# A change to a kernel

A Trainium2 kernel in raw Bass. Each change is traced through the code before it is run; then its result is given, and at the end why.

## The inputs

From the reference program:

~~~python
kernel_name = 'mk_early_fusion_d1_tok_img256_r4_c775e1'
~~~

The reference program's inputs, by name, type and shape:

~~~text
x: float32 [16, 1, 96, 96]
txt: float32 [16, 128, 64]
L0_tok_conv_w: float32 [4, 1, 2, 2]
L0_tok_conv_b: float32 [4]
L0_tok_wq: float32 [64, 64]
L0_tok_bq: float32 [64]
L0_tok_wk: float32 [64, 64]
L0_tok_bk: float32 [64]
L0_tok_wv: float32 [64, 64]
L0_tok_bv: float32 [64]
L0_tok_wo: float32 [64, 64]
L0_tok_bo: float32 [64]
L0_attn_base_phases: float32 [2048, 64]
L0_attn_Wk1: float32 [64, 64]
L0_attn_bk1: float32 [64]
L0_attn_Wk2: float32 [64, 32]
L0_attn_bk2: float32 [32]
L0_attn_Wq1: float32 [64, 64]
L0_attn_bq1: float32 [64]
L0_attn_Wq2: float32 [64, 32]
L0_attn_bq2: float32 [32]
L0_attn_Wvc: float32 [64, 64]
L0_attn_bvc: float32 [64]
L0_attn_Wvp: float32 [64, 64]
L0_attn_bvp: float32 [64]
L0_attn_Wg1: float32 [64, 16]
L0_attn_bg1: float32 [16]
L0_attn_Wg2: float32 [16, 2]
L0_attn_bg2: float32 [2]
L0_attn_ln_g: float32 [64]
L0_attn_ln_b: float32 [64]
L0_attn_Wo: float32 [64, 64]
L0_attn_bo: float32 [64]
L0_ffn_Wg: float32 [64, 8]
L0_ffn_bg: float32 [8]
L0_ffn_W1: float32 [8, 64, 256]
L0_ffn_b1: float32 [8, 256]
L0_ffn_W2: float32 [8, 256, 64]
L0_ffn_b2: float32 [8, 64]
~~~

## The kernel

This version passes the check below. Parts that the changes do not touch are left out, as marked.

~~~python
from contextlib import ExitStack
import numpy as np
import concourse.bass as bass
from concourse import mybir
F32 = mybir.dt.float32
F32R = mybir.dt.float32r
ACT = mybir.ActivationFunctionType
ALU = mybir.AluOpType
AX = mybir.AxisListType
B, IMG, D, TXT = 16, 96, 64, 128
CH = 4
PATCH = (IMG // 2) ** 2 // D
SI = CH * PATCH
SC = SI // 2
L = SI + TXT
NP = B // 2
COLS = NP * L
NWIN = COLS // 128
GW = [3, 4, 4, 4, 2]
NG = len(GW)
GC = [128 * sum(GW[:g]) for g in range(NG)]
assert sum(GW) == NWIN
E, HID = 8, 256
MCH = [(m, min(128, L - m)) for m in range(0, L, 128)]
MOFF = [0, L, 2 * L - 128]
MEND = MOFF[2] + L - 256
EPS = 1e-5
WARM_UP = 10
LAST_PAIR = [(GC[g] + 128 * GW[g] - 1) // L for g in range(NG)]
LAST_GROUP = [sum(c < L * (b + 1) for c in GC) - 1 for b in range(NP)]
TWO_PI_1 = 6.28125
TWO_PI_2 = float(np.float32(np.round((2 * np.pi - TWO_PI_1) * 2 ** 22) / 2 ** 22))
TWO_PI_3 = float(np.float32(2 * np.pi - TWO_PI_1 - TWO_PI_2))
ROUND = 1.5 * 2.0 ** 23
PI32 = 3.1415925
COL = {}
# ... lines 37 to 40 left out
NCOL = sum(n for _, n in COL.values())
ROW = {}
for _name, _n in [("bvc", 64), ("bo", 64), ("bg1", 16), ("wg2", 32), ("bg2", 2), ("bg", 8), ("rank", 8)]:
    ROW[_name] = (sum(n for _, n in ROW.values()), _n)
NROW = sum(n for _, n in ROW.values())
SPL = {}
for _name, _n in [("kq1", 128), ("vc", 64), ("vp", 256), ("g1", 16), ("gate", 8)]:
    SPL[_name] = (sum(n for _, n in SPL.values()), _n)
NSPL = sum(n for _, n in SPL.values())
MEM_BANK = [2 + 2 * (b % 2) for b in range(NP)]
VAL_BANK = [0] * NP
REC_BANK = [1] * NP
OUT_BANK = [4, 5]
PAIR_AT = {
    "qkv": (0, 0), "scores": (1, 1), "exps": (1, 4.7), "probs_n": (2, 0.5), "probs_t": (2, 4.5),
    "mix": (3, 3), "tok_out": (4, 4), "hidden": (9, 8), "phases": (10, 7.5), "phase_abs": (11, 0.4),
    "content": (11, 8.5), "values": (15, 8.6), "streams": (16, 0.6),
    "memory": (18, 8), "recall": (20, 7.5),
}
LN1_AT = {
    "h0_t": (5, 2.5), "ln1_stats": (6, 0.2), "ln1_norm": (6, 8.7), "xn_t": (7, 2.7),
    "residual": (7, 6.5), "mix_gate": (8, 6.784), "gate_z": (8, 6.785), "gate_t": (9, 7.6),
    "gate_p": (10, 12.2),
}
FIRST_AT = {
    "combine": (-7, 7.682), "ln2_stats": (-7, 8.2), "ln2_norm": (-6, 9), "norm_s": (-4, 0.7),
    "attn_out": (-4, 8.41), "ln3_stats": (-4, 8.6), "ln3_norm": (-2, 0.7), "xn2_t": (-1, 0.7),
    "route": (-1, 4.204), "route_t": (0, 10.2), "weights_t": (1, 8.5),
}
LATER_AT = {
    "combine": (-10, 10.6), "ln2_stats": (-10, 12), "ln2_norm": (-8, 0.05), "norm_s": (-7, 5.5),
    "attn_out": (-7, 10.2), "ln3_stats": (-7, 12), "ln3_norm": (-6, 11.4), "xn2_t": (-4, 10.2),
    "route": (-4, 10.998), "route_t": (-2, 0.3), "weights_t": (-2, 10.1),
}
EXPERT_AT = {
    "expert": (0, 10), "expert_out": (1, 10.5),
}
TRIG_AT = [
    (18, 1), (18, 1.1), (19, 19.372), (19, 20), (20, 20), (21, 20), (22, 20.53), (23, 20),
]
EXPERTS = 28
LN1_SHIFT = [0, 0, 0, 0, 0]
SHIFT = [0, 1, 1, 1, 1]
WARM = [
    (10, 9.5, 2), (12, 9.5, 2), (13, 9.5, 2), (14, 9.5, 2), (15, 9.5, 2), (17, 9.5, 2), (27, 0.5, 4),
    (28, 10.05, 6),
]
def make_plan():
    plan = [(slot, order, "keep_warm", n) for slot, order, n in WARM]
    plan.append((12, 0.6, "bias_t", 0))
    for b in range(NP):
        plan += [(slot + b, order, stage, b) for stage, (slot, order) in PAIR_AT.items()]
    plan += [(slot, order, "trig", b) for b, (slot, order) in enumerate(TRIG_AT)]
    for g in range(NG):
        plan += [(slot + LAST_PAIR[g] + LN1_SHIFT[g], order, stage, g) for stage, (slot, order) in LN1_AT.items()]
        start = EXPERTS + E * g
        steps = FIRST_AT if g == 0 else LATER_AT
        plan += [(slot + start + SHIFT[g], order, stage, g) for stage, (slot, order) in steps.items()]
        for e in range(E):
            plan += [(slot + start + e, order, stage, E * g + e) for stage, (slot, order) in EXPERT_AT.items()]
        plan.append((start + E + 1, 10.7, "finish", g))
    return [(stage, i) for _, _, stage, i in sorted(plan)]
PLAN = make_plan()
def fusion_block(nc, x_a, x_b, cols_d, tokw_d, phase_d, rows_d, attw_d, spl_d, txt_d, const_d, w1_d,
                 w2_d, b2_d, sel_d, out):
    with ExitStack() as ctx:
        def sb(name, shape, dt=F32):
            return ctx.enter_context(nc.sbuf_tensor(name, shape, dt))
        def sem(name):
            return ctx.enter_context(nc.semaphore(name))
# ... lines 111 to 114 left out
        ident = sb("ident", [128, 128])
        mask = sb("mask", [128, MEND])
# ... lines 117 to 125 left out
        phase = sb("phase", [128, 2, L])
        turns = sb("turns", [128, L])
        turn_p = sb("turn_p", [128, 2, L])
        turn_n = sb("turn_n", [128, 2, L])
# ... lines 130 to 134 left out
        featf = flat[:, 1152:2304].rearrange("p (b s) -> p b s", b=NP)
        early = sb("early", [128, 2 * NP * SI])
        qs = early[:, 0:NP * SI].rearrange("p (b s) -> p b s", b=NP)
        ks = early[:, NP * SI:2 * NP * SI].rearrange("p (b s) -> p b s", b=NP)
# ... lines 139 to 143 left out
        probs_t = early_p[:, 8 * SI:].rearrange("p (n h s) -> p n h s", n=2, h=2)
        mem = early_p[:, 0:4 * MEND].rearrange("p (n h s) -> p n h s", n=2, h=2)
# ... lines 146 to 154 left out
        xt = sb("xt", [128, COLS])
# ... lines 156 to 164 left out
        trig = sb("trig", [128, 2, COLS])
        vc = sb("vc", [128, NP, 384])
# ... lines 167 to 183 left out
        dl = sb("dl", [128, NG, 8])
        tl = sb("tl", [128, NG, 8])
        wsp = sb("wsp", [128, 4, 16])
        wt = sb("wt", [16, 2, 512])
        scaled = vs[:, :, :].rearrange("p (n a) c -> p n (a c)", n=2)
        acc = sb("acc", [128, 2, 512])
        b2_col = sb("b2_col", [128, E])
        wide = sb("wide", [128, 2, E, 512])
        rows_of = [nc.dram_tensor(f"rows_of{g}", [16, 128 * GW[g]], F32, kind="Internal").ap() for g in range(NG)]
        ps = ctx.enter_context(nc.psum_tensor("ps", [128, 8, 512], F32))
        ld = {n: sem("ld_" + n) for n in ("pixa", "pixb", "cols", "tokw", "phase", "rows", "attw", "spl",
                                          "txt", "ident", "mask", "w1", "w2", "b2", "diag")}
        S = {n: sem(n) for n in (
            "conv", "qk_mm", "v_mm", "qk_sb", "v_sb", "score_mm", "rowmax", "exps", "rowinv", "pnorm",
            "pt_mm", "pt_v", "pt_a", "mix_mm", "mix_sb", "tok_mm", "h0_sb",
            "ht_mm", "h0t", "xt_mm", "xt_sb", "mg_mm", "mg_z", "mg_t", "mg_p", "res_bo", "res_1",
            "zeros", "hid_mm", "hid_sb", "vp_mm", "vp_used", "vc_mm", "vc_sb", "ph_mm", "ph_sb",
            "ph_abs", "trig_sb", "cum_sb", "pos_sb", "reduced", "base_abs", "base_trig", "base_n", "consts",
# ... lines 202 to 211 left out
        def col(name, i=0, lo=0, hi=128):
            c = COL[name][0] + i
            return cols[lo:hi, c:c + 1]
        def row(name):
            a, n = ROW[name]
            return rows[:, a:a + n]
        def spl_cols(name):
            a, n = SPL[name]
            return spl_d[:, a:a + n]
        def diag(tile):
            return tile[:, :, :].rearrange("p h d -> p (h d)")
        def blocks(ap, width=64):
            return ap.rearrange("p (k d) -> p k d", d=width)
        def spread(ap, n, width=64):
            return ap.unsqueeze(2).to_broadcast([128, n, width])
        def over(ap, n):
            return ap.unsqueeze(1).to_broadcast([128, n, ap.shape[-1]])
        def nb(g):
            return 2 * GW[g]
        def cut(g):
            return slice(GC[g], GC[g] + 128 * GW[g])
        def added(g, e):
            return (E - 1) * g + e
        def xt_steps(g):
            return [range(w, min(w + 2, GW[g])) for w in range(0, GW[g], 2)]
        XT_DONE = [sum(len(xt_steps(k)) for k in range(g + 1)) for g in range(NG)]
        NXT = XT_DONE[-1]
        BLK_BEFORE = [sum(nb(k) for k in range(g)) for g in range(NG)]
        block = ctx.enter_context(nc.Block())
        @block.sync
        def _(sp):
# ... lines 243 to 248 left out
            for h in range(2):
                r = slice(64 * h, 64 * h + 64)
                sp.dma_start(vp_w[r, :], spl_cols("vp")[r, 128 * h:128 * h + 128]).then_inc(ld["diag"], 16)
                sp.dma_start(vc_w[r, h, :], spl_cols("vc")[r, :]).then_inc(ld["diag"], 16)
                sp.dma_start(g1_w[r, h, :], spl_cols("g1")[r, :]).then_inc(ld["diag"], 16)
                sp.dma_start(gate_w[r, h, :], spl_cols("gate")[r, :]).then_inc(ld["diag"], 16)
            sp.dma_start(attw[:, :], attw_d).then_inc(ld["attw"], 16)
            sp.dma_start(mask[:, :], const_d[:, 128:]).then_inc(ld["mask"], 16)
            sp.dma_start(w1[:, :], w1_d).then_inc(ld["w1"], 16)
            sp.dma_start(w2[:, :, :], w2_d).then_inc(ld["w2"], 16)
            sp.dma_start(b2[:, :], b2_d[0:16, :]).then_inc(ld["b2"], 16)
            def spread_weights(g):
                n = 128 * GW[g]
                sp.wait_ge(S["wt_sb"], g + 1)
                sp.dma_start(rows_of[g], wt[:, g % 2, 0:n]).then_inc(S["rows_out"], 16)
                if g >= 2:
                    sp.wait_ge(S["scaled_sb"], E * (g - 1))
                sp.wait_ge(S["rows_out"], 16 * (g + 1))
                for q in range(E // 2):
                    for h in range(2):
                        src = rows_of[g][8 * h + 2 * q:8 * h + 2 * q + 2, :].unsqueeze(0).to_broadcast([64, 2, n])
                        sp.dma_start(wide[64 * h:64 * h + 64, g % 2, 2 * q:2 * q + 2, 0:n], src)\
                            .then_inc(wide_ld[q], 16)
# ... lines 272 to 282 left out
        def _(pool):
            steps = [0]
            def link(ins):
                steps[0] += 1
                ins.then_inc(S["pchain"], 1)
                pool.wait_ge(S["pchain"], steps[0])
            link(pool.memset(ones[:, :], 1.0))
            pool.memset(ones[:, L:L + 1], 0.0).then_inc(S["consts"], 1)
            link(pool.memset(minus_half[:, :], -0.5))
            link(pool.memset(vc_w[:, :, :], 0.0))
            link(pool.memset(g1_w[:, :, :], 0.0))
            pool.memset(gate_w[:, :, :], 0.0).then_inc(S["zeros"], 1)
            pool.wait_ge(S["base_trig"], 1)
            pool.tensor_tensor(turn_n[:, :, :], turn_p[:, :, :], over(phase[:, 1, :], 2), ALU.mult)\
                .then_inc(S["base_n"], 1)
            pool.wait_ge(S["base_n"], 1)
            def root(kind, g):
                pool.wait_ge(var_ok[kind], g + 1)
                pool.tensor_tensor(rstd[:, kind, g % 2, 0:nb(g)], vare[:, kind, g % 2, 0:nb(g)],
                                   minus_half[:, 0:nb(g)], ALU.pow).then_inc(rstd_ok[kind], 1)
            for stage, i in PLAN:
                if stage == "ln1_stats":
                    root(0, i)
                elif stage == "residual":
                    pool.wait_ge(ld["rows"], 16)
                    pool.wait_ge(xn_ok[0], i + 1)
                    pool.tensor_tensor(blocks(res[:, cut(i)]), blocks(res[:, cut(i)]),
                                       over(row("bo"), nb(i)), ALU.add).then_inc(S["res_bo"], 1)
                    pool.wait_ge(S["res_bo"], i + 1)
                    pool.tensor_tensor(res[:, cut(i)], res[:, cut(i)], xn[:, i % 2, 0:128 * GW[i]],
                                       ALU.add).then_inc(S["res_1"], 1)
# ... lines 314 to 330 left out
        def _(act):
# ... lines 332 to 336 left out
            for v in range(2):
                act.wait_ge(ld["pixa" if v == 0 else "pixb"], 16)
                for c in range(CH):
                    act.activation(feat[:, 4 * v:4 * v + 4, c, :], pix[:, v, 0, :].rearrange("p (b s) -> p b s", b=4),
                                   ACT.Identity, scale=col("conv_w", 4 * c), bias=col("conv_b", c))\
                        .then_inc(S["tap0"], 1)
                if v == 0:
                    act.wait_ge(S["reduced"], 1)
                    act.activation(turn_p[:, 1, :], phase[:, 0, :], ACT.Sin)
                    act.activation(turns[:, :], phase[:, 0, :], ACT.Abs).then_inc(S["base_abs"], 1)
                    act.wait_ge(S["base_abs"], 1)
                    act.activation(turn_p[:, 0, :], turns[:, :], ACT.Sin, scale=-1.0, bias=col("half_pi"))\
                        .then_inc(S["base_trig"], 1)
            for stage, i in PLAN:
                if stage == "qkv":
                    act.wait_ge(S["v_mm"], i + 1)
                    if i >= 4:
                        act.wait_ge(S["mix_mm"], i - 3)
                    act.activation(vs[0:SC, i % 4, :], ps[0:SC, 1, 0:256], ACT.Copy).then_inc(S["v_sb"], 1)
                elif stage == "exps":
                    act.wait_ge(S["rowmax"], i + 1)
                    for k in range(4):
                        ins = act.activation(probs[0:SC, i % 2, k, :],
                                             ps[0:SC, 2 + 2 * (i % 2) + k // 2, SI * (k % 2):SI * (k % 2) + SI],
                                             ACT.Exp, bias=negmax[0:SC, i % 2, k:k + 1],
                                             accum_out=rsum[0:SC, i % 2, k:k + 1])
                    ins.then_inc(S["exps"], 1)
                elif stage == "probs_t":
                    act.wait_ge(S["pt_mm"], i + 1)
                    act.activation(probs_t[0:SC, i % 2, 1, :], ps[0:SC, 3 + 2 * (i % 2), 0:2 * SI], ACT.Copy)\
                        .then_inc(S["pt_a"], 1)
                elif stage == "mix":
                    act.wait_ge(S["mix_mm"], i + 1)
                    act.activation(mixed[:, i % 2, :], ps[:, 7, 0:SI], ACT.Identity, bias=col("bv"))\
                        .then_inc(S["mix_sb"], 1)
                elif stage == "tok_out":
                    act.wait_ge(S["tok_mm"], i + 1)
                    act.activation(h0s[:, i, 0:SI], ps[:, 6, 0:SI], ACT.Identity, bias=col("bo"))\
                        .then_inc(S["h0_sb"], 1)
# ... lines 376 to 425 left out
                elif stage == "weights_t":
                    act.wait_ge(S["wt_mm"], i + 1)
                    if i >= 2:
                        act.wait_ge(S["rows_out"], 16 * (i - 1))
                    act.activation(wt[:, i % 2, 0:128 * GW[i]], ps[0:16, 6, 0:128 * GW[i]], ACT.Copy)\
                        .then_inc(S["wt_sb"], 1)
                elif stage == "expert":
                    g = i // E
# ... lines 434 to 443 left out
        def _(dve):
            steps = [0]
            def link(ins):
                steps[0] += 1
                ins.then_inc(S["vchain"], 1)
                dve.wait_ge(S["vchain"], steps[0])
            dve.wait_ge(ld["phase"], 16)
            raw = phase[:, 0, :]
            link(dve.tensor_scalar(turns[:, :], raw, float(1 / (2 * np.pi)), ROUND, ALU.mult, ALU.add))
            link(dve.tensor_scalar(turns[:, :], turns[:, :], ROUND, None, ALU.subtract))
            for part in (TWO_PI_1, TWO_PI_2, TWO_PI_3):
                link(dve.scalar_tensor_tensor(out=raw, in0=turns[:, :], scalar=-part, in1=raw,
                                              op0=ALU.mult, op1=ALU.add))
            dve.tensor_scalar(raw, raw, PI32, -PI32, ALU.min, ALU.max).then_inc(S["reduced"], 1)
            dve.wait_ge(ld["cols"], 16)
            dve.wait_ge(ld["pixa"], 16)
            def conv_tap(v, tap):
                for c in range(CH):
                    if tap == 1:
                        dve.wait_ge(S["tap0"], 4 * v + c + 1)
                    else:
                        dve.wait_ge(S["conv"], 12 * v + 4 * (tap - 2) + c + 1)
                    o = feat[:, 4 * v:4 * v + 4, c, :]
                    dve.scalar_tensor_tensor(out=o, in0=pix[:, v, tap, :].rearrange("p (b s) -> p b s", b=4),
                                             scalar=col("conv_w", 4 * c + tap), in1=o, op0=ALU.mult, op1=ALU.add)\
                        .then_inc(S["conv"], 1)
            for tap in range(1, 4):
                conv_tap(0, tap)
            def mixer_weights():
                dve.wait_ge(ld["rows"], 16)
                wg2 = row("wg2").rearrange("p (a k) -> p a k", a=2)
                dve.tensor_tensor(gd[:, :], wg2[:, 0, :], wg2[:, 1, :], ALU.subtract)
                link(dve.tensor_tensor(gb[:, :], row("bg2")[:, 0:1], row("bg2")[:, 1:2], ALU.subtract))
# ... lines 477 to 494 left out
            def normalise(kind, g, dst):
                n = nb(g)
                dve.wait_ge(rstd_ok[kind], g + 1)
                dve.wait_ge(centred[kind], g + 1)
                return dve.tensor_tensor(blocks(dst[:, 0:64 * n]), blocks(dst[:, 0:64 * n]),
                                         spread(rstd[:, kind, g % 2, 0:n], n), ALU.mult)
            def pick(n, values, one_hot, best):
                link(dve.tensor_reduce(best, values, AX.X, ALU.max))
                link(dve.tensor_tensor(eq[:, 0:n, :], values, spread(best, n, 8), ALU.is_equal))
                link(dve.tensor_tensor(eq[:, 0:n, :], eq[:, 0:n, :], over(row("rank"), n), ALU.mult))
                link(dve.tensor_reduce(top[:, 3, 0:n], eq[:, 0:n, :], AX.X, ALU.max))
                link(dve.tensor_tensor(one_hot, eq[:, 0:n, :], spread(top[:, 3, 0:n], n, 8), ALU.is_equal))
            for stage, i in PLAN:
                if stage == "qkv":
                    dve.wait_ge(S["qk_mm"], i + 1)
                    dve.tensor_scalar(qs[:, i, :], ps[:, 0, 0:SI], col("bq"), float(D) ** -0.5, ALU.add, ALU.mult)
                    dve.tensor_scalar(ks[:, i, :], ps[:, 0, SI:2 * SI], col("bk"), None, ALU.add)\
                        .then_inc(S["qk_sb"], 1)
                    if i == 0:
                        mixer_weights()
                        dve.wait_ge(ld["pixb"], 16)
# ... lines 516 to 523 left out
                elif stage == "probs_n":
                    dve.wait_ge(S["exps"], i + 1)
                    dve.reciprocal(rinv[0:SC, i % 2, :], rsum[0:SC, i % 2, :]).then_inc(S["rowinv"], 1)
                    dve.wait_ge(S["rowinv"], i + 1)
                    dve.tensor_tensor(probs[0:SC, i % 2, :, :], probs[0:SC, i % 2, :, :],
                                      rinv[0:SC, i % 2, :].unsqueeze(2).to_broadcast([SC, 4, SI]), ALU.mult)\
                        .then_inc(S["pnorm"], 1)
                elif stage == "probs_t":
                    dve.wait_ge(S["pt_mm"], i + 1)
                    dve.tensor_copy(probs_t[0:SC, i % 2, 0, :], ps[0:SC, 2 + 2 * (i % 2), 0:2 * SI])\
                        .then_inc(S["pt_v"], 1)
                elif stage == "ln1_stats":
                    dve.wait_ge(S["h0t"], i + 1)
                    if i >= 2:
# ... lines 538 to 558 left out
                elif stage == "content":
                    dve.wait_ge(S["vc_mm"], i + 1)
                    if i == 0:
                        dve.wait_ge(ld["rows"], 16)
                    tail = MCH[2][1]
                    dve.tensor_tensor(blocks(vc[:, i, 0:256]), blocks(ps[:, 1, 0:256]), over(row("bvc"), 4), ALU.add)
                    dve.tensor_tensor(blocks(vc[0:tail, i, 256:384]), blocks(ps[0:tail, 1, 256:384]),
                                      row("bvc")[0:tail, :].unsqueeze(1).to_broadcast([tail, 2, 64]), ALU.add)\
                        .then_inc(S["vc_sb"], 1)
                elif stage == "streams":
                    dve.wait_ge(S["vp_mm"], i + 1)
                    if i == 0:
                        dve.wait_ge(S["base_trig"], 1)
                        dve.wait_ge(S["consts"], 1)
                        dve.wait_ge(S["score_mm"], NP)
# ... lines 574 to 587 left out
                elif stage == "memory":
                    dve.wait_ge(S["mem_mm"], i + 1)
                    if i == 0:
                        dve.wait_ge(ld["mask"], 16)
                        dve.wait_ge(S["mix_mm"], NP)
                    if i >= 2:
                        dve.wait_ge(S["rec_mm"], i - 1)
                    b0, full, tail = MEM_BANK[i], MOFF[2], MCH[2][1]
                    dve.tensor_tensor(mem[:, i % 2, :, 0:full], ps[:, b0:b0 + 2, 0:full],
                                      over(mask[:, 0:full], 2), ALU.mult)
                    dve.tensor_tensor(mem[0:tail, i % 2, :, full:MEND], ps[0:tail, b0:b0 + 2, full:MEND],
                                      mask[0:tail, full:MEND].unsqueeze(1).to_broadcast([tail, 2, tail]), ALU.mult)\
                        .then_inc(S["mem_sb"], 1)
                elif stage == "combine":
                    n = nb(i)
# ... lines 603 to 678 left out
        def _(pe):
            reader = {}
            def take(bank, read_out, count):
                if bank in reader:
                    pe.wait_ge(*reader[bank])
                reader[bank] = (S[read_out], count)
# ... lines 685 to 688 left out
            for stage, i in PLAN:
# ... lines 690 to 694 left out
                elif stage == "qkv":
                    if i == 0:
                        pe.wait_ge(ld["tokw"], 16)
                    pe.wait_ge(S["conv"], 12 if i < 4 else 24)
                    take(0, "qk_sb", i + 1)
                    pe.matmul(ps[:, 0, 0:SI], wq, featf[:, i, :], start=True, stop=True)
                    pe.matmul(ps[:, 0, SI:2 * SI], wk, featf[:, i, :], start=True, stop=True).then_inc(S["qk_mm"], 1)
                    take(1, "v_sb", i + 1)
                    for c in range(2):
                        ins = pe.matmul(ps[0:SC, 1, 128 * c:128 * c + 128], featf[:, i, SC * c:SC * c + SC], wv,
                                        start=True, stop=True)
                    ins.then_inc(S["v_mm"], 1)
                elif stage == "scores":
                    pe.wait_ge(S["qk_sb"], i + 1)
                    take(2 + 2 * (i % 2), "pt_v", i + 1)
                    take(3 + 2 * (i % 2), "pt_a", i + 1)
                    for c in range(2):
                        for h in range(2):
                            r = slice(64 * h, 64 * h + 64)
                            ins = pe.matmul(ps[0:SC, 2 + 2 * (i % 2) + h, SI * c:SI * c + SI],
                                            qs[r, i, SC * c:SC * c + SC], ks[r, i, :], start=True, stop=True)
                    ins.then_inc(S["score_mm"], 1)
                elif stage == "probs_t":
                    pe.wait_ge(S["pnorm"], i + 1)
                    if i == 0:
                        pe.wait_ge(ld["ident"], 16)
                    for h in range(2):
                        for c in range(2):
                            for t in range(2):
                                ins = pe.transpose(ps[0:SC, 2 + 2 * (i % 2) + h, SI * t + SC * c:SI * t + SC * c + SC],
                                                   probs[0:SC, i % 2, 2 * h + c, SC * t:SC * t + SC],
                                                   ident[0:SC, 0:SC])
                    ins.then_inc(S["pt_mm"], 1)
                elif stage == "mix":
                    pe.wait_ge(S["pt_v"], i + 1)
                    pe.wait_ge(S["pt_a"], i + 1)
                    pe.wait_ge(S["v_sb"], i + 1)
                    take(7, "mix_sb", i + 1)
                    for t in range(2):
# ... lines 734 to 791 left out
                elif stage == "content":
                    pe.wait_ge(S["xt_sb"], XT_DONE[LAST_GROUP[i]])
                    take(1, "vc_sb", i + 1)
                    for k, (m, size) in enumerate(MCH):
                        ins = pe.matmul(ps[0:size, 1, 128 * k:128 * k + 128], xt[:, L * i + m:L * i + m + size],
                                        diag(vc_w), start=True, stop=True)
                    ins.then_inc(S["vc_mm"], 1)
                elif stage == "phases":
# ... lines 800 to 810 left out
                elif stage == "memory":
                    pe.wait_ge(S["trig_sb"], i + 1)
                    take(MEM_BANK[i], "mem_sb", i + 1)
                    take(MEM_BANK[i] + 1, "mem_sb", i + 1)
                    for k, (m, size) in enumerate(MCH):
                        for h in range(2):
                            r = slice(64 * h, 64 * h + 64)
                            ins = pe.matmul(ps[0:size, MEM_BANK[i] + h, MOFF[k]:MOFF[k] + L - m],
                                            trig[r, 0, L * i + m:L * i + m + size], trig[r, 1, L * i + m:L * i + L],
                                            start=True, stop=True)
                    ins.then_inc(S["mem_mm"], 1)
                elif stage == "recall":
                    pe.wait_ge(S["mem_sb"], i + 1)
                    pe.wait_ge(S["vc_sb"], i + 1)
                    take(REC_BANK[i], "rec_sb", i + 1)
                    for k, (m, size) in enumerate(MCH):
                        for h in range(2):
                            o = 128 * k + 64 * h
                            ins = pe.matmul(ps[64 * h:64 * h + 64, REC_BANK[i], m:L], vc[0:size, i, o:o + 64],
                                            mem[0:size, i % 2, h, MOFF[k]:MOFF[k] + L - m],
                                            start=(k == 0), stop=(k == len(MCH) - 1))
                    ins.then_inc(S["rec_mm"], 1)
                elif stage == "combine":
                    pe.wait_ge(S["rec_sb"], LAST_PAIR[i] + 1)
                    pe.wait_ge(S["pos_sb"], LAST_PAIR[i] + 1)
                    take(6, "comb_sb", i + 1)
                    take(7, "comb_sb", i + 1)
# ... lines 838 to 864 left out
                elif stage == "weights_t":
                    pe.wait_ge(S["route_w"], i + 1)
                    take(6, "wt_sb", i + 1)
                    for w in range(GW[i]):
                        ins = pe.transpose(ps[0:16, 6, 128 * w:128 * w + 128], wsp[:, w, :], ident[:, :])
                    ins.then_inc(S["wt_mm"], 1)
                elif stage == "bias_t":
                    pe.wait_ge(ld["b2"], 16)
                    pe.wait_ge(ld["ident"], 16)
                    take(6, "b2_sb", 1)
                    pe.transpose(ps[:, 6, 0:16], b2[:, :], ident[0:16, 0:16]).then_inc(S["b2_mm"], 1)
                elif stage == "finish":
                    pe.wait_ge(S["acc_sb"], added(i, E - 1))
# ... lines 878 to 910 left out
def _stack(a):
    return np.concatenate([a, a], axis=0)
def _diagonal(a):
    out = np.zeros((128, 128), np.float32)
    out[0:64, 0:64] = a
    out[64:128, 64:128] = a
    return out
def kernel(**inputs):
# ... lines 919 to 928 left out
    col = {
        "conv_w": np.broadcast_to(tok["conv_w"].reshape(1, 16), (128, 16)),
        "conv_b": np.broadcast_to(tok["conv_b"].reshape(1, 4), (128, 4)),
        "bq": _stack(tok["bq"]), "bk": _stack(tok["bk"]), "bv": _stack(tok["bv"]), "bo": _stack(tok["bo"]),
        "kq1": np.concatenate([att["bk1"], att["bq1"]]),
        "k2": np.concatenate([att["bk2"]] * 4), "q2": np.concatenate([att["bq2"]] * 4),
# ... lines 935 to 939 left out
    row = {"bvc": att["bvc"], "bo": att["bo"], "bg1": att["bg1"], "wg2": att["Wg2"].T.reshape(-1),
           "bg2": att["bg2"], "bg": ffn["bg"], "rank": np.arange(8, 0, -1)}
# ... lines 942 to 945 left out
    mask = np.zeros((128, MEND), np.float32)
    for o, (m, size) in zip(MOFF, MCH):
# ... lines 948 to 956 left out
    phases = _stack(att["base_phases"][0:L].T)
# ... lines 958 to 977 left out
    args = [nc.dram_tensor(k, v.shape, F32, kind="ExternalInput").ap() for k, v in arrays.items()]
    out = nc.dram_tensor("out_0", (B * L, D), F32, kind="ExternalOutput").ap()
# ... lines 980 to 983 left out
~~~

## The check

Each version is built for the chip and then run in the instruction-level simulator with its race detector on. The run must end, and the outputs must be finite and agree with the reference within bounds. A version can fail by a data race, a semaphore race, a deadlock, NaN or inf, wrong values, a read of memory that it has not written, or a refusal by the build. The simulator fills memory that was never written with NaN and refuses most reads of bytes that still belong to an earlier tile.

## Change 1, to the kernel above

~~~diff
--- before.py
+++ after.py
@@ -22,8 +22,10 @@
 assert sum(GW) == NWIN
 E, HID = 8, 256
 MCH = [(m, min(128, L - m)) for m in range(0, L, 128)]
+CHUNK = [(0, 0), (128, 128), (L - 128, 256)]
 MOFF = [0, L, 2 * L - 128]
 MEND = MOFF[2] + L - 256
+TAIL = L - 256
 EPS = 1e-5
 WARM_UP = 10
 LAST_PAIR = [(GC[g] + 128 * GW[g] - 1) // L for g in range(NG)]
@@ -51,56 +53,38 @@
 VAL_BANK = [0] * NP
 REC_BANK = [1] * NP
 OUT_BANK = [4, 5]
-PAIR_AT = {
-    "qkv": (0, 0), "scores": (1, 1), "exps": (1, 4.7), "probs_n": (2, 0.5), "probs_t": (2, 4.5),
-    "mix": (3, 3), "tok_out": (4, 4), "hidden": (9, 8), "phases": (10, 7.5), "phase_abs": (11, 0.4),
-    "content": (11, 8.5), "values": (15, 8.6), "streams": (16, 0.6),
-    "memory": (18, 8), "recall": (20, 7.5),
-}
-LN1_AT = {
-    "h0_t": (5, 2.5), "ln1_stats": (6, 0.2), "ln1_norm": (6, 8.7), "xn_t": (7, 2.7),
-    "residual": (7, 6.5), "mix_gate": (8, 6.784), "gate_z": (8, 6.785), "gate_t": (9, 7.6),
-    "gate_p": (10, 12.2),
-}
-FIRST_AT = {
-    "combine": (-7, 7.682), "ln2_stats": (-7, 8.2), "ln2_norm": (-6, 9), "norm_s": (-4, 0.7),
-    "attn_out": (-4, 8.41), "ln3_stats": (-4, 8.6), "ln3_norm": (-2, 0.7), "xn2_t": (-1, 0.7),
-    "route": (-1, 4.204), "route_t": (0, 10.2), "weights_t": (1, 8.5),
-}
-LATER_AT = {
-    "combine": (-10, 10.6), "ln2_stats": (-10, 12), "ln2_norm": (-8, 0.05), "norm_s": (-7, 5.5),
-    "attn_out": (-7, 10.2), "ln3_stats": (-7, 12), "ln3_norm": (-6, 11.4), "xn2_t": (-4, 10.2),
-    "route": (-4, 10.998), "route_t": (-2, 0.3), "weights_t": (-2, 10.1),
-}
-EXPERT_AT = {
-    "expert": (0, 10), "expert_out": (1, 10.5),
-}
-TRIG_AT = [
-    (18, 1), (18, 1.1), (19, 19.372), (19, 20), (20, 20), (21, 20), (22, 20.53), (23, 20),
-]
-EXPERTS = 28
-LN1_SHIFT = [0, 0, 0, 0, 0]
-SHIFT = [0, 1, 1, 1, 1]
-WARM = [
-    (10, 9.5, 2), (12, 9.5, 2), (13, 9.5, 2), (14, 9.5, 2), (15, 9.5, 2), (17, 9.5, 2), (27, 0.5, 4),
-    (28, 10.05, 6),
-]
-def make_plan():
-    plan = [(slot, order, "keep_warm", n) for slot, order, n in WARM]
-    plan.append((12, 0.6, "bias_t", 0))
-    for b in range(NP):
-        plan += [(slot + b, order, stage, b) for stage, (slot, order) in PAIR_AT.items()]
-    plan += [(slot, order, "trig", b) for b, (slot, order) in enumerate(TRIG_AT)]
-    for g in range(NG):
-        plan += [(slot + LAST_PAIR[g] + LN1_SHIFT[g], order, stage, g) for stage, (slot, order) in LN1_AT.items()]
-        start = EXPERTS + E * g
-        steps = FIRST_AT if g == 0 else LATER_AT
-        plan += [(slot + start + SHIFT[g], order, stage, g) for stage, (slot, order) in steps.items()]
-        for e in range(E):
-            plan += [(slot + start + e, order, stage, E * g + e) for stage, (slot, order) in EXPERT_AT.items()]
-        plan.append((start + E + 1, 10.7, "finish", g))
-    return [(stage, i) for _, _, stage, i in sorted(plan)]
-PLAN = make_plan()
+ORDER = """
+qkv:0 qkv:1 scores:0 scores:1 exps:0 qkv:2 exps:1 probs_n:0 probs_n:1 probs_t:0 qkv:3 scores:2 probs_t:1 exps:2
+bias_t:0 exps:3 scores:3 probs_n:2 mix:0 qkv:4 probs_t:2 tok_out:0 mix:1 base:0 probs_n:3 qkv:5 tok_out:1
+probs_t:3 mix:2 scores:4 h0_t:0 exps:4 ln1_stats:0 mix:3 residual:0 tok_out:2 scores:5 qkv:6 tok_out:3 probs_n:4
+exps:5 qkv:7 h0_t:1 probs_t:4 ln1_norm:0 xn_t:0 probs_n:5 probs_t:5 ln1_stats:1 mix:4 scores:6 scores:7 gate_z:0
+mix_gate:0 exps:6 exps:7 probs_n:6 ln1_norm:1 content:0 mix:5 residual:1 tok_out:4 streams:0 probs_n:7 values:0
+xn_t:1 probs_t:6 ln1_stats:2 phase_abs:0 values:1 tok_out:5 mix:6 hidden:0 h0_t:2 probs_t:7 hidden:1 phases:0
+gate_t:0 hidden:2 streams:1 mix:7 ln1_norm:2 gate_p:0 tok_out:6 phases:1 phase_abs:1 tok_out:7 content:1
+mix_gate:1 residual:2 values:2 trig:0 gate_z:1 trig:1 memory:0 xn_t:2 gate_t:1 streams:2 phase_abs:2 content:2
+ln1_stats:3 phases:2 gate_z:2 hidden:3 phase_abs:3 residual:3 h0_t:3 ln1_norm:3 values:3 phases:3 hidden:4
+mix_gate:2 memory:1 memory:2 streams:3 trig:2 recall:0 xn_t:3 trig:3 recall:1 hidden:5 combine:0 phase_abs:4
+phases:4 recall:2 phases:5 h0_t:4 ln2_stats:0 gate_t:2 ln1_stats:4 values:4 ln2_norm:0 content:3 trig:4 memory:3
+memory:4 norm_s:0 phase_abs:5 content:4 attn_out:0 trig:5 hidden:6 gate_p:1 ln3_stats:0 ln1_norm:4 mix_gate:3
+gate_z:3 ln3_norm:0 recall:3 streams:4 phases:6 xn_t:4 content:5 hidden:7 memory:5 xn2_t:0 content:6 route:0
+expert:0 combine:1 route_t:0 expert:1 ln2_stats:1 phases:7 phase_abs:6 phase_abs:7 gate_z:4 ln2_norm:1 streams:5
+values:5 weights_t:0 recall:4 mix_gate:4 recall:5 expert_out:0 expert_out:1 norm_s:1 expert:2 attn_out:1
+ln3_stats:1 expert:3 gate_p:2 combine:2 trig:6 expert_out:2 trig:7 expert:4 ln3_norm:1 expert_out:3 xn2_t:1
+expert:5 ln2_stats:2 route:1 expert:6 expert_out:4 ln2_norm:2 route_t:1 expert_out:5 content:7 norm_s:2 memory:6
+attn_out:2 ln3_stats:2 expert:7 gate_p:3 gate_t:3 weights_t:1 expert_out:6 expert:8 memory:7 expert:9 ln3_norm:2
+expert_out:7 expert_out:8 gate_t:4 recall:6 xn2_t:2 values:6 recall:7 streams:6 expert_out:9 streams:7 expert:10
+finish:0 values:7 route:2 expert:11 expert_out:10 gate_p:4 expert:12 combine:3 residual:4 route_t:2 expert:13
+expert_out:11 expert_out:12 combine:4 ln2_stats:3 expert:14 ln2_norm:3 weights_t:2 expert_out:13 expert_out:14
+ln2_stats:4 ln2_norm:4 expert:15 norm_s:3 expert:16 expert_out:15 expert_out:16 expert:17 attn_out:3 ln3_stats:3
+norm_s:4 expert:18 expert_out:17 attn_out:4 ln3_norm:3 expert:19 expert_out:18 expert_out:19 expert:20 finish:1
+expert:21 expert_out:20 expert_out:21 ln3_stats:4 expert:22 xn2_t:3 expert:23 ln3_norm:4 route:3 route_t:3
+xn2_t:4 expert:24 expert_out:22 expert_out:23 weights_t:3 expert:25 finish:2 expert:26 expert_out:24
+expert_out:25 expert:27 expert_out:26 expert_out:27 expert:28 route:4 expert:29 expert_out:28 route_t:4
+expert:30 expert_out:29 expert:31 expert_out:30 weights_t:4 expert:32 expert_out:31 expert:33 expert_out:32
+expert:34 expert_out:33 expert:35 expert_out:34 expert:36 expert_out:35 expert:37 expert_out:36 expert:38
+expert_out:37 expert:39 expert_out:38 expert_out:39 finish:3 finish:4
+"""
+PLAN = [(name, int(i)) for name, i in (item.split(":") for item in ORDER.split())]
 def fusion_block(nc, x_a, x_b, cols_d, tokw_d, phase_d, rows_d, attw_d, spl_d, txt_d, const_d, w1_d,
                  w2_d, b2_d, sel_d, out):
     with ExitStack() as ctx:
@@ -184,7 +168,7 @@
         dl = sb("dl", [128, NG, 8])
         tl = sb("tl", [128, NG, 8])
         wsp = sb("wsp", [128, 4, 16])
-        wt = sb("wt", [16, 2, 512])
+        wt = sb("wt", [64, 2, 128])
         scaled = vs[:, :, :].rearrange("p (n a) c -> p n (a c)", n=2)
         acc = sb("acc", [128, 2, 512])
         b2_col = sb("b2_col", [128, E])
@@ -194,8 +178,8 @@
         ld = {n: sem("ld_" + n) for n in ("pixa", "pixb", "cols", "tokw", "phase", "rows", "attw", "spl",
                                           "txt", "ident", "mask", "w1", "w2", "b2", "diag")}
         S = {n: sem(n) for n in (
-            "conv", "qk_mm", "v_mm", "qk_sb", "v_sb", "score_mm", "rowmax", "exps", "rowinv", "pnorm",
-            "pt_mm", "pt_v", "pt_a", "mix_mm", "mix_sb", "tok_mm", "h0_sb",
+            "conv", "q_mm", "v_mm", "q_sb", "k_sb", "v_sb", "score_mm", "rowmax", "exps", "rowinv", "pnorm",
+            "pt_mm", "pt_sb", "mix_mm", "mix_sb", "tok_mm", "h0_sb",
             "ht_mm", "h0t", "xt_mm", "xt_sb", "mg_mm", "mg_z", "mg_t", "mg_p", "res_bo", "res_1",
             "zeros", "hid_mm", "hid_sb", "vp_mm", "vp_used", "vc_mm", "vc_sb", "ph_mm", "ph_sb",
             "ph_abs", "trig_sb", "cum_sb", "pos_sb", "reduced", "base_abs", "base_trig", "base_n", "consts",
@@ -253,17 +237,23 @@
                 sp.dma_start(g1_w[r, h, :], spl_cols("g1")[r, :]).then_inc(ld["diag"], 16)
                 sp.dma_start(gate_w[r, h, :], spl_cols("gate")[r, :]).then_inc(ld["diag"], 16)
             sp.dma_start(attw[:, :], attw_d).then_inc(ld["attw"], 16)
-            sp.dma_start(mask[:, :], const_d[:, 128:]).then_inc(ld["mask"], 16)
+            sp.dma_start(mask[:, 0:MOFF[2]], const_d[:, 128:128 + MOFF[2]]).then_inc(ld["mask"], 16)
+            sp.dma_start(mask[128 - TAIL:128, MOFF[2]:MEND], const_d[0:TAIL, 128 + MOFF[2]:128 + MEND])\
+                .then_inc(ld["mask"], 16)
+            sp.dma_start(mask[0:128 - TAIL, MOFF[2]:MEND], const_d[TAIL:128, 128 + MOFF[2]:128 + MEND])\
+                .then_inc(ld["mask"], 16)
             sp.dma_start(w1[:, :], w1_d).then_inc(ld["w1"], 16)
             sp.dma_start(w2[:, :, :], w2_d).then_inc(ld["w2"], 16)
             sp.dma_start(b2[:, :], b2_d[0:16, :]).then_inc(ld["b2"], 16)
             def spread_weights(g):
                 n = 128 * GW[g]
                 sp.wait_ge(S["wt_sb"], g + 1)
-                sp.dma_start(rows_of[g], wt[:, g % 2, 0:n]).then_inc(S["rows_out"], 16)
+                for w in range(GW[g]):
+                    sp.dma_start(rows_of[g][:, 128 * w:128 * w + 128], wt[16 * w:16 * w + 16, g % 2, :])\
+                        .then_inc(S["rows_out"], 16)
                 if g >= 2:
                     sp.wait_ge(S["scaled_sb"], E * (g - 1))
-                sp.wait_ge(S["rows_out"], 16 * (g + 1))
+                sp.wait_ge(S["rows_out"], 16 * sum(GW[:g + 1]))
                 for q in range(E // 2):
                     for h in range(2):
                         src = rows_of[g][8 * h + 2 * q:8 * h + 2 * q + 2, :].unsqueeze(0).to_broadcast([64, 2, n])
@@ -291,11 +281,8 @@
             link(pool.memset(minus_half[:, :], -0.5))
             link(pool.memset(vc_w[:, :, :], 0.0))
             link(pool.memset(g1_w[:, :, :], 0.0))
+            link(pool.memset(wsp[:, :, :], 0.0))
             pool.memset(gate_w[:, :, :], 0.0).then_inc(S["zeros"], 1)
-            pool.wait_ge(S["base_trig"], 1)
-            pool.tensor_tensor(turn_n[:, :, :], turn_p[:, :, :], over(phase[:, 1, :], 2), ALU.mult)\
-                .then_inc(S["base_n"], 1)
-            pool.wait_ge(S["base_n"], 1)
             def root(kind, g):
                 pool.wait_ge(var_ok[kind], g + 1)
                 pool.tensor_tensor(rstd[:, kind, g % 2, 0:nb(g)], vare[:, kind, g % 2, 0:nb(g)],
@@ -303,6 +290,11 @@
             for stage, i in PLAN:
                 if stage == "ln1_stats":
                     root(0, i)
+                elif stage == "base":
+                    pool.wait_ge(S["base_trig"], 1)
+                    pool.tensor_tensor(turn_n[:, :, :], turn_p[:, :, :], over(phase[:, 1, :], 2), ALU.mult)\
+                        .then_inc(S["base_n"], 1)
+                    pool.wait_ge(S["base_n"], 1)
                 elif stage == "residual":
                     pool.wait_ge(ld["rows"], 16)
                     pool.wait_ge(xn_ok[0], i + 1)
@@ -340,15 +332,17 @@
                     act.activation(feat[:, 4 * v:4 * v + 4, c, :], pix[:, v, 0, :].rearrange("p (b s) -> p b s", b=4),
                                    ACT.Identity, scale=col("conv_w", 4 * c), bias=col("conv_b", c))\
                         .then_inc(S["tap0"], 1)
-                if v == 0:
+            for stage, i in PLAN:
+                if stage == "base":
                     act.wait_ge(S["reduced"], 1)
                     act.activation(turn_p[:, 1, :], phase[:, 0, :], ACT.Sin)
                     act.activation(turns[:, :], phase[:, 0, :], ACT.Abs).then_inc(S["base_abs"], 1)
                     act.wait_ge(S["base_abs"], 1)
                     act.activation(turn_p[:, 0, :], turns[:, :], ACT.Sin, scale=-1.0, bias=col("half_pi"))\
                         .then_inc(S["base_trig"], 1)
-            for stage, i in PLAN:
-                if stage == "qkv":
+                elif stage == "qkv":
+                    act.wait_ge(S["v_mm"], i + 1)
+                    act.activation(ks[:, i, :], ps[:, 1, 256:256 + SI], ACT.Identity, bias=col("bk")).then_inc(S["k_sb"], 1)
                     act.wait_ge(S["v_mm"], i + 1)
                     if i >= 4:
                         act.wait_ge(S["mix_mm"], i - 3)
@@ -363,8 +357,9 @@
                     ins.then_inc(S["exps"], 1)
                 elif stage == "probs_t":
                     act.wait_ge(S["pt_mm"], i + 1)
-                    act.activation(probs_t[0:SC, i % 2, 1, :], ps[0:SC, 3 + 2 * (i % 2), 0:2 * SI], ACT.Copy)\
-                        .then_inc(S["pt_a"], 1)
+                    b0 = 2 + 2 * (i % 2)
+                    act.activation(probs_t[0:SC, i % 2, :, :], ps[0:SC, b0:b0 + 2, 0:2 * SI], ACT.Copy)\
+                        .then_inc(S["pt_sb"], 1)
                 elif stage == "mix":
                     act.wait_ge(S["mix_mm"], i + 1)
                     act.activation(mixed[:, i % 2, :], ps[:, 7, 0:SI], ACT.Identity, bias=col("bv"))\
@@ -426,8 +421,8 @@
                 elif stage == "weights_t":
                     act.wait_ge(S["wt_mm"], i + 1)
                     if i >= 2:
-                        act.wait_ge(S["rows_out"], 16 * (i - 1))
-                    act.activation(wt[:, i % 2, 0:128 * GW[i]], ps[0:16, 6, 0:128 * GW[i]], ACT.Copy)\
+                        act.wait_ge(S["rows_out"], 16 * sum(GW[:i - 1]))
+                    act.activation(wt[:, i % 2, :], ps[0:64, 6, 0:128], ACT.Copy)\
                         .then_inc(S["wt_sb"], 1)
                 elif stage == "expert":
                     g = i // E
@@ -447,14 +442,6 @@
                 steps[0] += 1
                 ins.then_inc(S["vchain"], 1)
                 dve.wait_ge(S["vchain"], steps[0])
-            dve.wait_ge(ld["phase"], 16)
-            raw = phase[:, 0, :]
-            link(dve.tensor_scalar(turns[:, :], raw, float(1 / (2 * np.pi)), ROUND, ALU.mult, ALU.add))
-            link(dve.tensor_scalar(turns[:, :], turns[:, :], ROUND, None, ALU.subtract))
-            for part in (TWO_PI_1, TWO_PI_2, TWO_PI_3):
-                link(dve.scalar_tensor_tensor(out=raw, in0=turns[:, :], scalar=-part, in1=raw,
-                                              op0=ALU.mult, op1=ALU.add))
-            dve.tensor_scalar(raw, raw, PI32, -PI32, ALU.min, ALU.max).then_inc(S["reduced"], 1)
             dve.wait_ge(ld["cols"], 16)
             dve.wait_ge(ld["pixa"], 16)
             def conv_tap(v, tap):
@@ -505,11 +492,19 @@
                 link(dve.tensor_reduce(top[:, 3, 0:n], eq[:, 0:n, :], AX.X, ALU.max))
                 link(dve.tensor_tensor(one_hot, eq[:, 0:n, :], spread(top[:, 3, 0:n], n, 8), ALU.is_equal))
             for stage, i in PLAN:
-                if stage == "qkv":
-                    dve.wait_ge(S["qk_mm"], i + 1)
-                    dve.tensor_scalar(qs[:, i, :], ps[:, 0, 0:SI], col("bq"), float(D) ** -0.5, ALU.add, ALU.mult)
-                    dve.tensor_scalar(ks[:, i, :], ps[:, 0, SI:2 * SI], col("bk"), None, ALU.add)\
-                        .then_inc(S["qk_sb"], 1)
+                if stage == "base":
+                    dve.wait_ge(ld["phase"], 16)
+                    raw = phase[:, 0, :]
+                    link(dve.tensor_scalar(turns[:, :], raw, float(1 / (2 * np.pi)), ROUND, ALU.mult, ALU.add))
+                    link(dve.tensor_scalar(turns[:, :], turns[:, :], ROUND, None, ALU.subtract))
+                    for part in (TWO_PI_1, TWO_PI_2, TWO_PI_3):
+                        link(dve.scalar_tensor_tensor(out=raw, in0=turns[:, :], scalar=-part, in1=raw,
+                                                      op0=ALU.mult, op1=ALU.add))
+                    dve.tensor_scalar(raw, raw, PI32, -PI32, ALU.min, ALU.max).then_inc(S["reduced"], 1)
+                elif stage == "qkv":
+                    dve.wait_ge(S["q_mm"], i + 1)
+                    dve.tensor_scalar(qs[:, i, :], ps[:, 0, 0:SI], col("bq"), float(D) ** -0.5, ALU.add, ALU.mult)\
+                        .then_inc(S["q_sb"], 1)
                     if i == 0:
                         mixer_weights()
                         dve.wait_ge(ld["pixb"], 16)
@@ -528,10 +523,6 @@
                     dve.tensor_tensor(probs[0:SC, i % 2, :, :], probs[0:SC, i % 2, :, :],
                                       rinv[0:SC, i % 2, :].unsqueeze(2).to_broadcast([SC, 4, SI]), ALU.mult)\
                         .then_inc(S["pnorm"], 1)
-                elif stage == "probs_t":
-                    dve.wait_ge(S["pt_mm"], i + 1)
-                    dve.tensor_copy(probs_t[0:SC, i % 2, 0, :], ps[0:SC, 2 + 2 * (i % 2), 0:2 * SI])\
-                        .then_inc(S["pt_v"], 1)
                 elif stage == "ln1_stats":
                     dve.wait_ge(S["h0t"], i + 1)
                     if i >= 2:
@@ -560,10 +551,7 @@
                     dve.wait_ge(S["vc_mm"], i + 1)
                     if i == 0:
                         dve.wait_ge(ld["rows"], 16)
-                    tail = MCH[2][1]
-                    dve.tensor_tensor(blocks(vc[:, i, 0:256]), blocks(ps[:, 1, 0:256]), over(row("bvc"), 4), ALU.add)
-                    dve.tensor_tensor(blocks(vc[0:tail, i, 256:384]), blocks(ps[0:tail, 1, 256:384]),
-                                      row("bvc")[0:tail, :].unsqueeze(1).to_broadcast([tail, 2, 64]), ALU.add)\
+                    dve.tensor_tensor(blocks(vc[:, i, :]), blocks(ps[:, 1, 0:384]), over(row("bvc"), 6), ALU.add)\
                         .then_inc(S["vc_sb"], 1)
                 elif stage == "streams":
                     dve.wait_ge(S["vp_mm"], i + 1)
@@ -588,15 +576,12 @@
                 elif stage == "memory":
                     dve.wait_ge(S["mem_mm"], i + 1)
                     if i == 0:
-                        dve.wait_ge(ld["mask"], 16)
+                        dve.wait_ge(ld["mask"], 48)
                         dve.wait_ge(S["mix_mm"], NP)
                     if i >= 2:
                         dve.wait_ge(S["rec_mm"], i - 1)
-                    b0, full, tail = MEM_BANK[i], MOFF[2], MCH[2][1]
-                    dve.tensor_tensor(mem[:, i % 2, :, 0:full], ps[:, b0:b0 + 2, 0:full],
-                                      over(mask[:, 0:full], 2), ALU.mult)
-                    dve.tensor_tensor(mem[0:tail, i % 2, :, full:MEND], ps[0:tail, b0:b0 + 2, full:MEND],
-                                      mask[0:tail, full:MEND].unsqueeze(1).to_broadcast([tail, 2, tail]), ALU.mult)\
+                    b0 = MEM_BANK[i]
+                    dve.tensor_tensor(mem[:, i % 2, :, :], ps[:, b0:b0 + 2, 0:MEND], over(mask[:, :], 2), ALU.mult)\
                         .then_inc(S["mem_sb"], 1)
                 elif stage == "combine":
                     n = nb(i)
@@ -696,18 +681,19 @@
                     if i == 0:
                         pe.wait_ge(ld["tokw"], 16)
                     pe.wait_ge(S["conv"], 12 if i < 4 else 24)
-                    take(0, "qk_sb", i + 1)
-                    pe.matmul(ps[:, 0, 0:SI], wq, featf[:, i, :], start=True, stop=True)
-                    pe.matmul(ps[:, 0, SI:2 * SI], wk, featf[:, i, :], start=True, stop=True).then_inc(S["qk_mm"], 1)
+                    take(0, "q_sb", i + 1)
+                    pe.matmul(ps[:, 0, 0:SI], wq, featf[:, i, :], start=True, stop=True).then_inc(S["q_mm"], 1)
                     take(1, "v_sb", i + 1)
+                    pe.matmul(ps[:, 1, 256:256 + SI], wk, featf[:, i, :], start=True, stop=True)
                     for c in range(2):
                         ins = pe.matmul(ps[0:SC, 1, 128 * c:128 * c + 128], featf[:, i, SC * c:SC * c + SC], wv,
                                         start=True, stop=True)
                     ins.then_inc(S["v_mm"], 1)
                 elif stage == "scores":
-                    pe.wait_ge(S["qk_sb"], i + 1)
-                    take(2 + 2 * (i % 2), "pt_v", i + 1)
-                    take(3 + 2 * (i % 2), "pt_a", i + 1)
+                    pe.wait_ge(S["q_sb"], i + 1)
+                    pe.wait_ge(S["k_sb"], i + 1)
+                    take(2 + 2 * (i % 2), "pt_sb", i + 1)
+                    take(3 + 2 * (i % 2), "pt_sb", i + 1)
                     for c in range(2):
                         for h in range(2):
                             r = slice(64 * h, 64 * h + 64)
@@ -726,8 +712,7 @@
                                                    ident[0:SC, 0:SC])
                     ins.then_inc(S["pt_mm"], 1)
                 elif stage == "mix":
-                    pe.wait_ge(S["pt_v"], i + 1)
-                    pe.wait_ge(S["pt_a"], i + 1)
+                    pe.wait_ge(S["pt_sb"], i + 1)
                     pe.wait_ge(S["v_sb"], i + 1)
                     take(7, "mix_sb", i + 1)
                     for t in range(2):
@@ -792,8 +777,8 @@
                 elif stage == "content":
                     pe.wait_ge(S["xt_sb"], XT_DONE[LAST_GROUP[i]])
                     take(1, "vc_sb", i + 1)
-                    for k, (m, size) in enumerate(MCH):
-                        ins = pe.matmul(ps[0:size, 1, 128 * k:128 * k + 128], xt[:, L * i + m:L * i + m + size],
+                    for k, (m, _) in enumerate(CHUNK):
+                        ins = pe.matmul(ps[:, 1, 128 * k:128 * k + 128], xt[:, L * i + m:L * i + m + 128],
                                         diag(vc_w), start=True, stop=True)
                     ins.then_inc(S["vc_mm"], 1)
                 elif stage == "phases":
@@ -812,22 +797,22 @@
                     pe.wait_ge(S["trig_sb"], i + 1)
                     take(MEM_BANK[i], "mem_sb", i + 1)
                     take(MEM_BANK[i] + 1, "mem_sb", i + 1)
-                    for k, (m, size) in enumerate(MCH):
+                    for k, (m, q) in enumerate(CHUNK):
                         for h in range(2):
                             r = slice(64 * h, 64 * h + 64)
-                            ins = pe.matmul(ps[0:size, MEM_BANK[i] + h, MOFF[k]:MOFF[k] + L - m],
-                                            trig[r, 0, L * i + m:L * i + m + size], trig[r, 1, L * i + m:L * i + L],
+                            ins = pe.matmul(ps[:, MEM_BANK[i] + h, MOFF[k]:MOFF[k] + L - q],
+                                            trig[r, 0, L * i + m:L * i + m + 128], trig[r, 1, L * i + q:L * i + L],
                                             start=True, stop=True)
                     ins.then_inc(S["mem_mm"], 1)
                 elif stage == "recall":
                     pe.wait_ge(S["mem_sb"], i + 1)
                     pe.wait_ge(S["vc_sb"], i + 1)
                     take(REC_BANK[i], "rec_sb", i + 1)
-                    for k, (m, size) in enumerate(MCH):
+                    for k, (_, q) in enumerate(CHUNK):
                         for h in range(2):
                             o = 128 * k + 64 * h
-                            ins = pe.matmul(ps[64 * h:64 * h + 64, REC_BANK[i], m:L], vc[0:size, i, o:o + 64],
-                                            mem[0:size, i % 2, h, MOFF[k]:MOFF[k] + L - m],
+                            ins = pe.matmul(ps[64 * h:64 * h + 64, REC_BANK[i], q:L], vc[:, i, o:o + 64],
+                                            mem[:, i % 2, h, MOFF[k]:MOFF[k] + L - q],
                                             start=(k == 0), stop=(k == len(MCH) - 1))
                     ins.then_inc(S["rec_mm"], 1)
                 elif stage == "combine":
@@ -865,9 +850,8 @@
                 elif stage == "weights_t":
                     pe.wait_ge(S["route_w"], i + 1)
                     take(6, "wt_sb", i + 1)
-                    for w in range(GW[i]):
-                        ins = pe.transpose(ps[0:16, 6, 128 * w:128 * w + 128], wsp[:, w, :], ident[:, :])
-                    ins.then_inc(S["wt_mm"], 1)
+                    pe.transpose(ps[0:64, 6, 0:128], wsp[:, :, :].rearrange("p w k -> p (w k)"), ident[:, :])\
+                        .then_inc(S["wt_mm"], 1)
                 elif stage == "bias_t":
                     pe.wait_ge(ld["b2"], 16)
                     pe.wait_ge(ld["ident"], 16)
~~~

### Trace

1. The hunks in order.
- Constants: `CHUNK`, `TAIL`. SI=144, SC=72, L=272, NP=8, NWIN=17, MOFF=[0,272,416], MEND=432, TAIL=16.
- The computed plan becomes the literal `ORDER`, with a new stage `base` and no `keep_warm`.
- `wt` goes from [16,2,512] to [64,2,128]. Semaphores `qk_mm, qk_sb, pt_v, pt_a` become `q_mm, q_sb, k_sb, pt_sb`.
- The mask loads with three DMAs. `rows_of` is filled by GW[g] DMAs.
- Pool: memset of `wsp`; the `turn_n` product moves to `base`. ACT and DVE: phase work moves to `base`.
- ACT evacuates K from bank 1 and both `probs_t` banks. `weights_t` stays one copy, now of `ps[0:64, 6, 0:128]`.
- DVE: full-height `content` and `memory`. PE: K in bank 1, third chunk from token 144, one `weights_t` transpose.

2. Third chunk geometry. PE `memory` writes `MOFF[k]:MOFF[k]+L-q`: 0:272, 272:416, 416:432, inside one 512-column bank. The stationary slice for k=2 is `L*i+144 : L*i+272`, which stays in pair i, covered by `trig_sb` i+1. Row r of chunk 2 is token 144+r, so the tail tokens 256..271 sit at rows 112..127. Content uses the same m=144, so the `vc` rows agree. Recall sums 128 rows into columns 256:272.
Are tokens 144..255 counted twice? The mask puts `const_d[0:16, ...]` at rows 112:128 and `const_d[16:128, ...]` at rows 0:112. The host starts with `np.zeros((128, MEND))` and walks `zip(MOFF, MCH)`, where the third size is 16; the fill lines are left out, but the old kernel used only the first 16 rows there. If the rest remain zero, the duplicate tokens vanish.

3. Unwritten bytes in this path. `ps[:, 1, 0:384]` is fully written by three 128-row matmuls, then `vc[:, i, :]` in full. `ps[:, b0:b0+2, 0:432]` is written on all rows, so the zero mask multiplies finite values. Mask DMAs add 3×16 and DVE waits for 48. Recall's k=0 start clears its own quadrants and covers 0:272, so later k accumulate. Heads lie on partitions 0:64 and 64:128, in different quadrants. This closes.

4. K in bank 1. PE writes `ps[:, 1, 256:400]`, then V in 0:256 on rows 0:72. V's start flags clear bits but not data (the Trainium skill's PSUM page), and K does not accumulate again. ACT reads K after `v_mm`, increments `k_sb`, reads V, increments `v_sb`. The next writer of bank 1 waits for `v_sb`; ACT is strict FIFO, and the K read comes first. Scores wait for `q_sb` and `k_sb`. DVE's q read is in bank 0, released by `q_sb`. `early` is reused by `streams` only after `score_mm` 8.

5. `probs_t`: source [72,2,288] in banks b0, b0+1; destination [72,2,288]. Both are legal for ACT. WAR against mix i-2: PE order has mix:0 before probs_t:2, mix:1 before 3, mix:3 before 5, mix:5 before 7, and ACT waits for `pt_mm`. `mem` overlays this area, but DVE waits for `mix_mm` 8, and mix:7 precedes memory:0.

6. Weights. The transpose input is [128, 64] with index 16w+k, giving out[16w+k, token]. `wt[16w:16w+16]` goes to `rows_of[g][:, 128w:128w+128]`, so the row meaning is preserved. For g=0, GW=3, window 3 needs the Pool memset. That memset is linked, and `rstd_ok` from Pool reaches DVE before it writes `wsp`; `route_w` then orders PE after DVE. Groups with two windows read old finite values, which no DMA exports.
`rows_out` thresholds are 48, 112, 176, 240, 272, each the total of everything issued, and Sync waits before the next group. ACT at i=2 waits for 48; group 1's DMAs come after Sync saw 48, so no other increment can meet that wait. For i=4 it is 176, likewise.
Reuse of `wsp`: weights_t:0 precedes route:1 on PE, and the same holds for 1/2, 2/3 and 3/4.

7. Does `ORDER` deadlock? It is not topological: exps:3 precedes scores:3. ACT waits for `rowmax` 4 while PE continues; scores:3 needs `pt_sb` 2 from ACT's probs_t:1, already earlier. This closes.
streams:0 precedes values:0: DVE waits for `vp_mm`, and PE reaches values:0 through mix:5 and tok_out:4, whose probabilities were normalised earlier. probs_n:7 is behind streams:0 on DVE but only probs_t:7, later on PE, needs it.
memory:2 precedes trig:2: PE waits for `trig_sb` 3 while ACT can go on to it. DVE memory:2 waits for `rec_mm` 1 from recall:0, which needs `mem_sb` 1 and `vc_sb` of content:2, both earlier.
streams:5 precedes values:5; `vp_used` from streams:4 is earlier.

8. More of the order. `qkv` i=4..7 waits for mix 0..3, all earlier in the list. Scores 4..7 need `probs_t` 2..5, earlier. combine:0 needs pairs through 1, combine:1 through 3, combine:2 through 5, combine:3 through 7: the recalls and streams are all earlier. content:5 needs xn_t:3 and content:7 needs xn_t:4, earlier. memory:7 waits for `rec_mm` 6, and recall:5 is earlier. `mixed` reuse: tok_out:5 before mix:7.
phase_abs:0 precedes hidden:0, and gate_p:3 precedes gate_t:3. These deadlock only if one engine owns both sides; those ACT and DVE lines are left out, so this stays open.

9. `base`: DVE reduces `raw` after the phase DMA, ACT waits for `reduced`, Pool for `base_trig`. The stage stands before streams:0 and, on Pool, before ln1_stats:0. No cycle appears. DVE links and the ACT `base_abs` wait are carried over.

10. `wide_ld`: weights_t:2 now precedes expert:15, whereas it followed it. Can group 2's loads overwrite group 1's or meet its waits? The buffer is `g % 2`, and Sync waits for `scaled_sb` 8, so group 0 is finished. The `wide_ld` waits are in left-out lines. The old plan likewise issued weights_t:1 at (35,10.1) before expert_out:6 at (35,10.5), so overlap of neighbouring groups is not newly introduced, though that does not prove safety.

11. Late residual:4: its `xn[:, 0]` must survive combine:2 and later. Whether later norms use `xn` is in left-out lines. finish:3 after group 4's experts is safe for `acc`: group 3 uses slot 1 and group 4 slot 0, whose finish:2 precedes expert_out:32.

12. Weighing. No printed line gives a certain fault. The riskiest new access is the full-height third chunk, closed by the mask placement at rows 112:128 and by the fully written `vc`. The main remaining risk is a hang or race from the literal order in unseen stages. The forecast is a pass.

Verdict before the run: it passes the check (chance of passing: 77 in 100).

### Result

The version passed the check. It also gave the right result on a Trainium2 chip.

## Why change 1 passed

A near version failed with a data race:

~~~text
PsumBankConflict: PSUM bank conflict (core 0): Activation READ(ps) and the earlier PE WRITE(ps) both use PSUM bank 1, partitions 0-31, and nothing orders them: the earlier instruction is PE instruction #14 and engine Activation is only synchronized with PE instructions through #12.
Prior Instruction I-1963 :  PE Matmult out=[dt.float32@ps_set+640:[[4096, 72], [1, 128]]] in=[dt.float32@tokw_set+384:[[512, 128], [1, 128]], dt.float32@arena_set+1224:[[4096, 128], [1, 72]]] start_tensor_calc=True stop_tensor_calc=True tile_size=(128, 128) tile_position=(0, 0)  update:S[v_mm]++1
[cut]
~~~

From that version to this one (the hunks that bear on the fault; one other is left out):

~~~diff
--- before.py
+++ after.py
@@ -198,5 +179,5 @@
                                           "txt", "ident", "mask", "w1", "w2", "b2", "diag")}
         S = {n: sem(n) for n in (
-            "conv", "q_mm", "k_mm", "v_mm", "q_sb", "k_sb", "v_sb", "score_mm", "rowmax", "exps", "rowinv", "pnorm",
+            "conv", "q_mm", "v_mm", "q_sb", "k_sb", "v_sb", "score_mm", "rowmax", "exps", "rowinv", "pnorm",
             "pt_mm", "pt_sb", "mix_mm", "mix_sb", "tok_mm", "h0_sb",
             "ht_mm", "h0t", "xt_mm", "xt_sb", "mg_mm", "mg_z", "mg_t", "mg_p", "res_bo", "res_1",
@@ -361,5 +342,5 @@
                         .then_inc(S["base_trig"], 1)
                 elif stage == "qkv":
-                    act.wait_ge(S["k_mm"], i + 1)
+                    act.wait_ge(S["v_mm"], i + 1)
                     act.activation(ks[:, i, :], ps[:, 1, 256:256 + SI], ACT.Identity, bias=col("bk")).then_inc(S["k_sb"], 1)
                     act.wait_ge(S["v_mm"], i + 1)
@@ -704,5 +685,5 @@
                     pe.matmul(ps[:, 0, 0:SI], wq, featf[:, i, :], start=True, stop=True).then_inc(S["q_mm"], 1)
                     take(1, "v_sb", i + 1)
-                    pe.matmul(ps[:, 1, 256:256 + SI], wk, featf[:, i, :], start=True, stop=True).then_inc(S["k_mm"], 1)
+                    pe.matmul(ps[:, 1, 256:256 + SI], wk, featf[:, i, :], start=True, stop=True)
                     for c in range(2):
                         ins = pe.matmul(ps[0:SC, 1, 128 * c:128 * c + 128], featf[:, i, SC * c:SC * c + SC], wv,
~~~

The easiest break is PSUM bank 1 in `qkv`. K now sits in `ps[:, 1, 256:256 + SI]`, beside V's two matmuls in columns 0:256, so ACT reading K shares a bank with PE still writing V. The rule is the Trainium skill's PSUM page: two engines on one bank × quadrant at once collide, even at disjoint columns.

The line that keeps it right is ACT's first `act.wait_ge(S["v_mm"], i + 1)`. `v_mm` is incremented on the last V matmul, and matmuls complete in program order, so all three bank 1 writes are finished before the read. The next writer waits for `v_sb` through `take`, which ACT raises after both reads.

The near version waited for `k_mm`, raised by the K matmul alone. Its message names ACT's read against PE #14, raising `v_mm`, with ACT synchronised only through #12. The output at `ps_set+640` is bank 1 column 128, the second V matmul; #12 is likely the K matmul. The K read at columns 256:400 shares no bytes with it; the bank is the conflict.

The reshaped third chunk also holds: full-height writes fill every row read, and the shifted mask places the 16 tail rows at 112:128.

The trace in hindsight. The forecast was right. Step 4 decided it: it followed "ACT reads K after `v_mm`" and the release by `v_sb`, though it argued from accumulation bits and never named the bank conflict that the wait prevents; step 12 ranked the third chunk as riskier. One sentence in step 8 is too strong: a stage listed before its producer can hang not only where "one engine owns both sides" but also through a chain of waits across engines, which is what step 7 traced for streams:0. The counts 48, 112, 176, 240, 272, the slots (35,10.1) and (35,10.5), and the pair limits 1, 3, 5, 7 recount correctly.

Steps 2, 8, 10 and 11 leaned on left-out lines: the mask fill, `phase_abs` and `gate_p` order, the `wide_ld` waits and `xn` reuse. The pass settles these for this order in the simulator, and the correct chip output agrees for the run made.

To carry over. When a matmul output moves into a PSUM bank that later matmuls also write, check that the reader on another engine waits for every write to that bank × quadrant that is not itself ordered after the read, not just for the write of its own columns.
